# A change to a kernel

A Trainium2 kernel in raw Bass. Each change is traced through the code before it is run; then its result is given, and at the end why.

## The inputs

From the reference program:

~~~python
kernel_name = 'mk_conv_attn_hybrid_d2_conv_nchw384_bd3b13'
~~~

The reference program's inputs, by name, type and shape:

~~~text
x: float32 [8, 384, 32, 32]
L0_conv_norm_w: float32 [384]
L0_conv_in_proj_w: float32 [768, 384]
L0_conv_conv1d_w: float32 [384, 4]
L0_conv_conv1d_b: float32 [384]
L0_conv_x_proj_w: float32 [56, 384]
L0_conv_dt_proj_w: float32 [384, 24]
L0_conv_dt_proj_b: float32 [384]
L0_conv_A_log: float32 [384, 16]
L0_conv_D_param: float32 [384]
L0_conv_out_proj_w: float32 [384, 384]
L0_conv_scale_mod: float32 [1]
L0_conv_dw_w: float32 [384, 3, 3]
L0_conv_dw_b: float32 [384]
L0_conv_res_scale: float32 [1]
L1_attn_Wq: float32 [384, 384]
L1_attn_bq: float32 [384]
L1_attn_Wk: float32 [384, 384]
L1_attn_bk: float32 [384]
L1_attn_Wv: float32 [384, 384]
L1_attn_bv: float32 [384]
L1_attn_Wo: float32 [384, 384]
L1_attn_bo: float32 [384]
L1_ffn_c_fc_1: float32 [1536, 32]
L1_ffn_c_fc_2: float32 [1, 12]
L1_ffn_c_proj_1: float32 [32, 1536]
L1_ffn_c_proj_2: float32 [12, 1]
~~~

## The kernel

This version passes the check below. Parts that the changes do not touch are left out, as marked.

~~~python
from contextlib import ExitStack
import concourse.bass as bass
from concourse import mybir
F32 = mybir.dt.float32
BF16 = mybir.dt.bfloat16
ALU = mybir.AluOpType
ACT = mybir.ActivationFunctionType
AX = mybir.AxisListType.X
NB, C, HH, WW = 8, 384, 32, 32
L = HH * WW
KT = C // 128
HALF = L // 2
NS = 16
NTAP = 4
# ... lines 15 to 20 left out
WP = WW + 2
UP = L + 2 * (NTAP - 1)
ROWS = 2 * NS * KT
DROWS = NS * KT
VK = KT - 1
NG2 = 2 * NS
NHB = 5
YIN = 16 * (2 * NS + 1)
LAG = 2
(V_NW, V_CB, V_DTB, V_D, V_DWB, V_BQ, V_BK, V_BV, V_BO) = range(9)
V_CW, V_DW, V_A = 9, 13, 22
NV = V_A + NS
GROUPS = []
# ... lines 34 to 39 left out
LAST = [max(n for n, grp in enumerate(GROUPS) if any(h == g[0] for g in grp)) for h in range(NH)]
NG = len(GROUPS)
# ... lines 42 to 82 stand in the diff
    with ExitStack() as ctx:
        def sb(name, shape, dt=F32):
            return ctx.enter_context(nc.sbuf_tensor(name, shape, dt))
        def sem(name):
            return ctx.enter_context(nc.semaphore(name))
        vec = sb("vec", [128, KT, NV])
# ... lines 89 to 93 left out
        rs_col, g_col, eps6, eps5, bq_s = tiny[:, 0:1], tiny[:, 1:2], tiny[:, 2:3], tiny[:, 3:4], tiny[:, 4:7]
# ... lines 95 to 107 left out
        delta = [sb("delta", [128, KT, L]), xres]
        du_f = sb("du_f", [128, KT, L])
# ... lines 110 to 112 left out
        hb = [sb(f"hb{i}", [128, L]) for i in range(NHB)]
        b_row = [sb(f"b_row{i}", [128, L]) for i in range(2)]
        c_row = [sb(f"c_row{i}", [128, L]) for i in range(2)]
        narrow = sb("narrow", [128, L])
# ... lines 117 to 123 stand in the diff
        area1 = sb("area1", [128, KT * UP])
        area2 = sb("area2", [128, KT * L])
        prob = sb("prob", [128, L])
        pt = sb("pt", [128, L])
        xr_a, xr_b, xr_rest = pt[:, 0:HALF].bitcast(BF16), pt[:, HALF:L].bitcast(BF16), prob
        def tiled(area):
            return area[:, 0:KT * L].rearrange("p (k t) -> p k t", k=KT)
        ip_w = xn_area[:, 0:KT * 2 * C].rearrange("p (k e) -> p k e", k=KT)
# ... lines 132 to 144 stand in the diff
        q_pad = [t[:, :, :].rearrange("p k c -> p (k c)")[:, 0:L] for t in (w_ko, v_w)]
# ... lines 146 to 158 stand in the diff
            sem(n) for n in ("kept_set", "xn_in", "win_in", "out_dma", "kept_in"))
        kept_add = [sem(f"kept_add{k}") for k in range(KT)]
# ... lines 161 to 172 stand in the diff
        bc_out = [sem(f"bc_out{d}") for d in range(2)]
        b_in = [sem(f"b_in{i}") for i in range(2)]
# ... lines 175 to 178 left out
        ln_mean, ln_xc, ln_sq, ln_var, ln_log, ln_rs, ln_xn = (
            sem(n) for n in ("ln_mean", "ln_xc", "ln_sq", "ln_var", "ln_log", "ln_rs", "ln_xn"))
        pj_ready, pj_evac, s_ready, nmax_ready, p_ready, tr_ready, pt_ready, pv_done, rinv_ready, ctx_ready = (
            sem(n) for n in ("pj_ready", "pj_evac", "s_ready", "nmax_ready", "p_ready", "tr_ready", "pt_ready",
                             "pv_done", "rinv_ready", "ctx_ready"))
        ct_ready, ct_evac, wo_ready, wo_add = (sem(n) for n in ("ct_ready", "ct_evac", "wo_ready", "wo_add"))
        xr_ready, xr_step, fc_ready, h_ready, r_done, r_evac, fo_ready, x2_ready = (
            sem(n) for n in ("xr_ready", "xr_step", "fc_ready", "h_ready", "r_done", "r_evac", "fo_ready",
                             "x2_ready"))
        LOG_EXP = "natural_log_exp_and_others"
        def at(per, b, n):
            v = b * per + n
            return max(v, 0) if isinstance(v, int) else v
        def alone(b):
            return isinstance(b, int) and b == NB
        def scores_bank(b, n):
            return pBC[0] if alone(b) and n % 2 else pS
        def prob_bank(b, half):
# ... lines 197 to 202 stand in the diff
            iteration(0, True, False, True)
            with eng.Fori(1, NB - 1) as b:
# ... lines 205 to 215 left out
        def _(sp):
# ... lines 217 to 247 left out
            def beside_rows(kind, n, b, more):
# ... lines 249 to 259 left out
                elif (kind, n) == ("ctx_t", 5) and more:
                    sp.wait_ge(ct_evac, at(6, a, 6))
                    sp.dma_start(ip_w, w_in.rearrange("(k p) e -> p k e", p=128)).then_inc(win_in, 16)
# ... lines 263 to 272 stand in the diff
                if layer0:
                    sp.dma_start(kept[b], x[b]).then_inc(kept_set, 16)
# ... lines 275 to 319 left out
        def _(pe):
# ... lines 321 to 328 left out
            pe.wait_ge(prep_dve, 1)
            def project(bank, w, cols, src, toks, done):
# ... lines 331 to 343 stand in the diff
                        pe.wait_ge(delta_ready, at(6, b, 3))
                    elif t >= 6:
                        pe.wait_ge(xa_ready, at(6, b, t - 7))
                    for k in range(KT):
                        mm = pe.matmul(pW[:, t % 4, :], ip_w[:, k, 128 * m:128 * m + 128],
                                       xnp[:, k, 1 + 16 * c:17 + 16 * c, 1:1 + WW],
                                       start=(k == 0), stop=(k == KT - 1))
                    mm.then_inc(ip_ready, 1)
# ... lines 352 to 387 left out
            def average(bank, src, toks, done):
                for k in range(KT):
                    mm = pe.matmul(bank, ones_c, src[:, k, toks], start=(k == 0), stop=(k == KT - 1))
                mm.then_inc(done, 1)
            def step_size(b, d, k):
                g = KT * d + k
# ... lines 394 to 405 stand in the diff
                mm.then_inc(dt_ready, 1)
# ... lines 407 to 412 stand in the diff
                        pe.wait_ge(p_ready, at(NG, a, n - 1))
# ... lines 414 to 438 left out
            def item(kind, n, b):
# ... lines 440 to 442 left out
                elif kind == "ln_mean":
# ... lines 444 to 453 stand in the diff
                        pe.wait_ge(ln_sq, at(4, a, 2 * n + c + 1))
                        average(pW[:, 2 * c + 1, :], sq_of[n],
                                slice(c * HALF, (c + 1) * HALF), ln_var)
                elif kind == "proj":
# ... lines 458 to 460 left out
                        pe.wait_ge(k_in, at(16, a, 16))
# ... lines 462 to 470 stand in the diff
                                slice(c * HALF, (c + 1) * HALF), pj_ready)
# ... lines 472 to 552 left out
                elif kind == "mlp_out":
                    pe.wait_ge(r_evac, at(2, a, n + 1))
                    for m in range(KT):
                        mm = pe.matmul(pW[:, m, :], kout_w[:, 128 * m:128 * m + 128],
# ... lines 557 to 572 stand in the diff
                        out_project(b - 1, 0, 2)
                    for k in range(KT):
# ... lines 575 to 591 stand in the diff
                        item(kind, i, b)
            samples(pe, iteration)
        @block.scalar
        def _(act):
# ... lines 596 to 601 left out
            def narrow_copies(b, d):
                act.wait_ge(xd_ready, at(2, b, d + 1))
                act.copy(dtr[d][0:RANK, :], pW[32:56, 0:2, :].rearrange("p b t -> p (b t)")).then_inc(xd_evac, 1)
                act.copy(bc_raw[d], pW[0:32, 0:2, :].rearrange("p b t -> p (b t)")).then_inc(xd_evac, 1)
# ... lines 606 to 613 stand in the diff
                act.wait_ge(sp_abs, at(6, b, 3 * d + k + 1))
                act.activation(soft[d][k][:, :], soft[d][k][:, :], ACT.Exp, scale=-1.0).then_inc(sp_exp, 1)
            def soft_log(b, d, k):
                act.wait_ge(sp_exp, at(6, b, 3 * d + k + 1))
                act.activation(soft[d][k][:, :], soft[d][k][:, :], ACT.Ln, bias=1.0).then_inc(sp_ready, 1)
            def decay(b, r):
                d, k = r // DROWS, r % KT
                n = r % DROWS // KT
                act.wait_ge(m2_done, at(ROWS, b, r - 1))
                if r % DROWS < KT:
# ... lines 624 to 644 stand in the diff
            def copy_u1(b, i):
                act.wait_ge(cv_ready, at(12, b, 7 + i))
                act.activation(uc[1][:, 0, i * HALF:(i + 1) * HALF], pW[:, i % 4, :], ACT.Identity,
                               bias=vec[:, 0, V_CB:V_CB + 1]).then_inc(uc1_raw, 1)
            def silu_u1(b):
                act.wait_ge(uc1_raw, at(2, b, 2))
                act.activation(uc[1][:, 0, :], uc[1][:, 0, :], ACT.Silu).then_inc(uc1_ready, 1)
                for i in range(2, 6):
                    m, c = i // 2, i % 2
                    act.wait_ge(cv_ready, at(12, b, 7 + i))
                    act.activation(uc[1][:, m, c * HALF:(c + 1) * HALF], pW[:, i % 4, :], ACT.Silu,
                                   bias=vec[:, m, V_CB:V_CB + 1]).then_inc(uc1_ready, 1)
            def copy_z(b, t):
# ... lines 658 to 660 left out
                act.copy(zs[:, m, c * HALF:(c + 1) * HALF], pW[:, t % 4, :]).then_inc(ip_evac, 1)
            def silu_z(b):
# ... lines 663 to 668 stand in the diff
                    act.wait_ge(uc_ready, at(6, b, 2 * k + 2))
                    act.wait_ge(op_ready, at(6, b, 0))
                    act.activation(y[:, k, :], uc[0][:, k, :], ACT.Identity, scale=dcol).then_inc(yd_ready, 1)
                else:
# ... lines 673 to 687 stand in the diff
                act.wait_ge(pv_done, at(NG, a, g + 1))
                for t, (h, i, c0) in enumerate(GROUPS[g]):
                    cx = act.activation(ctxk[:, i, DH * h:DH * h + DH], pW[:, 3, DH * t:DH * t + DH], ACT.Identity,
                                        scale=stat[:, 2, st + t:st + t + 1])
# ... lines 692 to 699 left out
            def item(kind, n, b, early):
# ... lines 701 to 713 left out
                elif kind == "step_bc" and early:
                    narrow_copies(b, 1)
# ... lines 716 to 726 stand in the diff
                            act.wait_ge(du_ready, at(6, latest(b), 3))
# ... lines 728 to 734 stand in the diff
                    for c in range(2):
                        act.wait_ge(ln_var, at(4, a, 2 * n + c + 1))
                        act.activation(pW[:, 2 * c + 1, :], pW[:, 2 * c + 1, :], ACT.Ln, bias=eps5).then_inc(ln_log, 1)
                    for c in range(2):
                        act.wait_ge(ln_log, at(4, a, 2 * n + c + 1))
                        act.activation(pW[:, 2 * c + 1, :], pW[:, 2 * c + 1, :], ACT.Exp, scale=-0.5).then_inc(ln_rs, 1)
# ... lines 741 to 752 stand in the diff
                            ev = act.activation(kT[:, m, toks], bank, ACT.Identity, bias=vec[:, m, V_BK:V_BK + 1])
# ... lines 754 to 786 left out
                elif kind == "ctx_t" and not early:
                    m, c = n // 2, n % 2
                    act.wait_ge(ct_ready, at(6, a, n + 1))
                    act.activation(ctxT[:, m, c * HALF:(c + 1) * HALF], pW[:, n % 4, :], ACT.Identity,
                                   bias=vec[:, m, V_BV:V_BV + 1]).then_inc(ct_evac, 1)
                elif kind == "mlp_in" and not early:
# ... lines 793 to 799 stand in the diff
                        act.wait_ge(fc_ready, at(2 * NFG, a, g + 1))
# ... lines 801 to 805 left out
                    else:
                        act.wait_ge(r_done, at(2 * NFG, a, g))
# ... lines 808 to 840 stand in the diff
                    for k in range(KT):
# ... lines 842 to 847 stand in the diff
                    for r, d, n, k in rows():
                        for kind, i in beside(r, layer1, more):
# ... lines 850 to 852 left out
                        for kind, i in beside(r, layer1, more):
                            item(kind, i, b, False)
# ... lines 855 to 863 stand in the diff
                        item(kind, i, b, False)
            samples(act, iteration)
        @block.vector
        def _(dve):
# ... lines 868 to 894 left out
            def soft_sum(b, d, k):
                dve.wait_ge(sp_ready, at(6, b, 3 * d + k + 1))
                if d == 0:
                    dve.wait_ge(da_ready, at(ROWS, b, 0))
# ... lines 899 to 907 stand in the diff
                dve.wait_ge(kept_add[k], at(16, b, 16))
# ... lines 909 to 915 stand in the diff
                    if j == 0:
                        dve.wait_ge(xn_ready, at(3, b, k + 1))
# ... lines 918 to 926 stand in the diff
                dve.wait_ge(op_ready, at(6, b, t + 1))
                dve.wait_ge(kept_in, at(16, b, 16))
                dve.wait_ge(out_dma, at(16, b, 0))
                dve.scalar_tensor_tensor(out=xa[:, m, toks], in0=out_bank(t), scalar=g_col,
                                         in1=xres[:, m, toks], op0=ALU.mult, op1=ALU.add).then_inc(xa_ready, 1)
# ... lines 932 to 944 left out
            def item(kind, n, b, early):
# ... lines 946 to 952 stand in the diff
                            dve.wait_ge(ip_ready, at(12, latest(b), 12))
                        dve.wait_ge(ln_mean, at(4, a, 2 * n + c + 1))
# ... lines 955 to 961 stand in the diff
                        dve.tensor_tensor(lnx_of[n][:, :, toks], lnx_of[n][:, :, toks],
                                          pW[:, 2 * c + 1:2 * c + 2, :].broadcast_to([128, KT, HALF]), ALU.mult)\
# ... lines 964 to 973 left out
                elif (kind == "scores" and early == (n not in CROWDED) and n >= 2
# ... lines 975 to 977 left out
                    dve.wait_ge(p_ready, at(NG, a, g + 1))
# ... lines 979 to 989 stand in the diff
                    dve.tensor_tensor(xr_rest[:, :], pS, xr_a, ALU.subtract).then_inc(xr_step, 1)
                    dve.wait_ge(xr_step, at(5, a, 2))
                    dve.tensor_copy(xr_b, xr_rest[:, :]).then_inc(xr_step, 1)
                    dve.wait_ge(xr_step, at(5, a, 3))
# ... lines 994 to 1009 stand in the diff
                    for k in range(KT):
                        dve.scalar_tensor_tensor(out=xnp[:, k, 1:1 + HH, 1:1 + WW],
                                                 in0=xnext[:, k, :].rearrange("p (h w) -> p h w", w=WW),
                                                 scalar=vec[:, k, V_NW:V_NW + 1],
                                                 in1=rstd[:, :].rearrange("p (h w) -> p h w", w=WW),
                                                 op0=ALU.mult, op1=ALU.mult).then_inc(xn_ready, 1)
# ... lines 1016 to 1037 stand in the diff
                        scan_row(b, r, n, k, d)
                        output_row(b, r, n, k, d)
# ... lines 1040 to 1046 stand in the diff
                else:
                    for kind, i in ALONE:
# ... lines 1049 to 1052 left out
        def _(pool):
# ... lines 1054 to 1064 left out
            def item(kind, n, b, more):
                a = b - 1
                if (kind, n) == ("proj", 14):
                    pool.wait_ge(pj_ready, at(NPJ, a, 12))
                    pool.memset(q_pad[0], 0.0).then_inc(pad_e, 1)
                elif (kind, n) == ("scores", 0):
                    pool.wait_ge(pj_ready, at(NPJ, a, NPJ))
                    pool.memset(q_pad[1], 0.0).then_inc(pad_o, 1)
                elif (kind, n) == ("mlp", 4):
                    if more:
# ... lines 1075 to 1084 stand in the diff
                d, n, k = r // DROWS, r % DROWS // KT, r % KT
                g = NS * d + n
# ... lines 1087 to 1094 left out
            def sum_row(b, q):
# ... lines 1096 to 1102 left out
                else:
                    pool.wait_ge(y_in[k], at(YIN, b, 16 * (q // KT)))
# ... lines 1105 to 1115 stand in the diff
                        pool.dma_start(kept[b][128 * k:128 * k + 128, :], gate[:, k, :], accum_op=ALU.add)\
                            .then_inc(kept_add[k], 16)
# ... lines 1118 to 1150 left out
def kernel(**inputs):
# ... lines 1152 to 1155 left out
    at = {n[8:]: np.asarray(v) for n, v in inputs.items() if n.startswith("L1_attn_")}
# ... lines 1157 to 1177 left out
    for name, a in arrays.items():
        a = np.ascontiguousarray(a)
        feed[f"in_{name}"] = a
        args.append(nc.dram_tensor(f"in_{name}", a.shape, mybir.dt.from_np(a.dtype), kind="ExternalInput").ap())
# ... lines 1182 to 1187 left out
~~~

## The check

Each version is built for the chip and then run in the instruction-level simulator with its race detector on. The run must end, and the outputs must be finite and agree with the reference within bounds. A version can fail by a data race, a semaphore race, a deadlock, NaN or inf, wrong values, a read of memory that it has not written, or a refusal by the build. The simulator fills memory that was never written with NaN and refuses most reads of bytes that still belong to an earlier tile.

## Change 1, to the kernel above

~~~diff
--- before.py
+++ after.py
@@ -42,41 +42,37 @@
 NPJ = 20
 FGRP = 3
 NFG = NF // FGRP
-ITEMS = (
-    [("ln_mean", 0, 0.8), ("ln_var", 0, 0.9), ("ln_scale", 0, 0.765)]
-    + [("proj", t, (0.75, 0.75, 0.75, 0.75)[t // 6]) for t in range(NPJ)]
-    + [x for p in range(NG + 1) for x in (("scores", p, 0.9), ("values", p, 0.9))]
-    + [("ctx_t", g, 0.4) for g in range(6)]
-    + [("wo", t, 0.75) for t in range(6)]
-    + [("ln_mean", 1, 0.8), ("ln_var", 1, 0.9), ("ln_scale", 1, 0.9), ("mlp_in", 0, 1.395), ("mlp_split", 0, 0.7)]
-    + [x for c in range(2) for x in [("mlp", c * (NFG + 1) + q, 1.6 if q < NFG else 1.6) for q in range(NFG + 1)]
-       + [("mlp_out", c, 0.7)]]
-    + [("next_square", 0, 0.8), ("next_mean", 0, 1.0), ("next_norm", 0, 1.0)]
-)
-R0 = 11
-RS = 15
+FRONT = ([("proj", t, 2.0 if t < 12 else 1.6) for t in range(NPJ)]
+         + [x for p in range(NG + 1) for x in (("scores", p, 3.7), ("values", p, 3.7))]
+         + [("ctx_t", g, 0.8) for g in range(6)] + [("next_square", 0, 0.0)] + [("wo", t, 2.0) for t in range(6)])
+R0, R1 = 15, 66
+RS = 12
 STEPS = ([("step_z", n, n) for n in range(3)] + [("step_u", 0, 4), ("step_u", 1, 7), ("step_bc", 0, 9)]
-         + [("step_in", k, 9 + k) for k in range(KT)] + [("step_log", 0, 12)]
-         + [("step_skip", k, 12 + k) for k in range(KT)] + [("step_sum", k, 14 + k) for k in range(KT)]
-         + [("step_du", k, 19 + 2 * k) for k in range(KT)])
-APART = {("ln_var", 0): ("ln_mean", 0), ("ln_var", 1): ("ln_mean", 1), ("scores", 0): ("proj", NPJ - 1),
-         ("mlp_split", 0): ("mlp_in", 0), ("next_square", 0): ("mlp_out", 1)}
-def slots():
-    total = sum(w for _, _, w in ITEMS)
-    out, at = [[(kind, n) for kind, n, row in STEPS if row == r] for r in range(ROWS)], 0.0
-    for kind, n, w in ITEMS:
-        r = min(ROWS - 1, R0 + int(at * (ROWS - R0) / total))
-        if APART.get((kind, n)) in out[r]:
-            r += 1
-            at = (r - R0) * total / (ROWS - R0)
-        out[r].append((kind, n))
-        at += w
+         + [("step_skip", k, 9 + k) for k in range(KT)]
+         + [(kind, k, 15 + 2 * k + more) for k in range(KT) for kind, more in (("step_in", 0), ("step_sum", 1), ("step_copy", 2))])
+def norm(n, r):
+    return [("ln_mean", n, r), ("ln_xc", n, r + (2 if n == 0 else 1))] + [
+        (kind, n, r + (3 if n == 0 else 2) + i) for i, kind in enumerate(("ln_var", "ln_rs", "ln_apply"))]
+def mlp(c, r):
+    return [x for q in range(NFG) for x in (("mlp", c * (NFG + 1) + q, r + 2 * q), ("gelu", c * (NFG + 1) + q, r + 2 * q + 1))] + [
+        ("mlp", c * (NFG + 1) + NFG, r + 2 * NFG), ("mlp_out", c, r + 2 * NFG), ("mlp_add", c, r + 2 * NFG + 1)]
+def spread():
+    left, at, out = sum(w for _, _, w in FRONT), float(R0), []
+    for kind, n, w in FRONT:
+        if (kind, n) == ("scores", 0):
+            at = max(at, out[-1][2] + 1)
+        out.append((kind, n, int(at)))
+        at += w * (R1 - at) / max(left, 1e-9)
+        left -= w
     return out
-SLOTS = slots()
-NEXT = ("next_square", "next_mean", "next_norm")
+PLAN = (norm(0, 9) + spread() + [("next_mean", 0, R1), ("wo_last", 0, R1)] + norm(1, R1 + 1) + [("next_norm", 0, R1 + 3)]
+        + [("mlp_in", 0, R1 + 6), ("mlp_split", 0, R1 + 7), ("next_pads", 0, R1 + 7)]
+        + mlp(0, R1 + 8) + mlp(1, R1 + 18) + [("next_in", t, R1 + 28 + t // 3) for t in range(6)])
+SLOTS = [[(kind, n) for kind, n, row in STEPS + PLAN if row == r] for r in range(ROWS)]
+NEXT = ("next_square", "next_mean", "next_norm", "next_pads", "next_in")
 CROWDED = [n for n in range(1, NG + 1) if any({("values", n - 1), ("scores", n)} <= set(row) for row in SLOTS)]
 STEP = tuple({kind for kind, _, _ in STEPS})
-ALONE = [(kind, n) for kind, n, _ in ITEMS if kind not in NEXT]
+ALONE = [(kind, n) for kind, n, _ in PLAN if kind not in NEXT]
 def beside(r, layer1, more):
     return [(kind, n) for kind, n in SLOTS[r] if kind in STEP or layer1 and (more or kind not in NEXT)]
 def hybrid_block(nc, x, chan, scal, k128, k32, w_in, w_x, w_dt, w_out, wq, wk, wv, wo, fc1, fc2, pr1, pr2, kept, bc_rows, out):
@@ -117,7 +113,7 @@
         dtr = [narrow[32:33 + RANK, :], narrow[96:97 + RANK, :]]
         rr = narrow[64:64 + KI, :]
         fc_raw, fc_part = (t[:, 0:2, :].rearrange("p k t -> p (k t)")[:, 0:FF] for t in (zs, y))
-        early = du_f[:, 0, 0:256]
+        early = c_row[0][:, 0:256]
         xa = sb("xa", [128, KT, L])
         xn_area = sb("xn_area", [128, KT * L])
         area0 = sb("area0", [128, KT * HH * WP + KT * 2 * WP])
@@ -132,13 +128,13 @@
         xnp = area0[:, :].rearrange("p (k h w) -> p k h w", k=KT, h=HH + 2)
         up = area1[:, :].rearrange("p (k t) -> p k t", k=KT)
         uc_f = tiled(area2)
-        xnext, xsq, rstd = tiled(area2), tiled(area1), prob
+        xnext, xsq, rstd = tiled(area2), du_f, prob
         gate = du_f
-        soft = [[hb[0], hb[1], hb[2]], [tiled(area1)[:, k, :] for k in range(KT)]]
+        soft = [[hb[0], hb[1], hb[2]], [prob] * KT]
         uc = [uc_f, uc_b]
         du = [du_f, uc_b]
         xn1, xn2 = tiled(xn_area), tiled(area1)
-        sq_of = [tiled(area0), tiled(area2)]
+        sq_of = [tiled(area0), tiled(area0)]
         lnx_of = [xn1, xn2]
         cd = [v_w[:, :, :].rearrange("p k c -> p (k c)")[:, NTAP * 128 * m:NTAP * 128 * (m + 1)] for m in range(2)]
         cd.append(w_ko[:, :, :].rearrange("p k c -> p (k c)")[:, 0:NTAP * 128])
@@ -146,13 +142,13 @@
         qT, kT, ctxT = tiled(area0), tiled(area1), tiled(area0)
         vtok = area2[:, :].rearrange("p (j c) -> p j c", j=QT)
         ctxk = xn_area[:, :].rearrange("p (j c) -> p j c", j=QT)
-        hid = area0[:, 0:2 * FGRP * HALF].rearrange("p (s f t) -> p s f t", s=2, f=FGRP)
+        hid = du_f[:, :, :].rearrange("p k t -> p (k t)").rearrange("p (s f t) -> p s f t", s=2, f=FGRP)
         pBC = [ctx.enter_context(nc.psum_tensor(f"pBC{i}", [128, L], F32)) for i in range(2)]
         pW = ctx.enter_context(nc.psum_tensor("pW", [128, 4, HALF], F32))
         bc_raw = [pt[64 * d:64 * d + 32, :] for d in range(2)]
         pS = pW[:, 0:2, :].rearrange("p b t -> p (b t)")
         pT = pW[:, 2:4, :].rearrange("p b t -> p (b t)")
-        dt_bank = [pBC[0], pBC[1], pS, pT, pS, pT]
+        dt_bank = [pBC[0], pBC[1], pS, pT, pT, pT]
         consts_in, prep_act, prep_dve, prep_pe, prep_pool, fc_split = (
             sem(n) for n in ("consts_in", "prep_act", "prep_dve", "prep_pe", "prep_pool", "fc_split"))
         kept_set, xn_in, win_in, out_dma, kept_in = (
@@ -161,12 +157,12 @@
         pad_zero, sq_ready, ms_ready, ms_log, rstd_ready, xn_ready, ip_ready, ip_evac = (
             sem(n) for n in ("pad_zero", "sq_ready", "ms_ready", "ms_log", "rstd_ready", "xn_ready", "ip_ready",
                              "ip_evac"))
-        dw_step, dwt_ready, dwp_step, sig_ready, loc_ready, cd_ready, cv_ready, uc_ready, uc1_raw, uc1_ready, zs_ready = (
-            sem(n) for n in ("dw_step", "dwt_ready", "dwp_step", "sig_ready", "loc_ready", "cd_ready", "cv_ready",
+        dw_step, sig_ready, loc_ready, cd_ready, cv_ready, uc_ready, uc1_raw, uc1_ready, zs_ready = (
+            sem(n) for n in ("dw_step", "sig_ready", "loc_ready", "cd_ready", "cv_ready",
                              "uc_ready", "uc1_raw", "uc1_ready", "zs_ready"))
         xd_ready, xd_evac, yd_ready = (sem(n) for n in ("xd_ready", "xd_evac", "yd_ready"))
-        dt_ready, relu_done, sp_abs, sp_exp, sp_ready, delta_ready, du_ready = (
-            sem(n) for n in ("dt_ready", "relu_done", "sp_abs", "sp_exp", "sp_ready", "delta_ready", "du_ready"))
+        dt_ready, sum_ready, sp_abs, sp_exp, sp_ready, delta_ready, du_ready = (
+            sem(n) for n in ("dt_ready", "sum_ready", "sp_abs", "sp_exp", "sp_ready", "delta_ready", "du_ready"))
         da_ready, m1_done, scan_done, m2_done = (
             sem(n) for n in ("da_ready", "m1_done", "scan_done", "m2_done"))
         y_in = [sem(f"y_in{k}") for k in range(KT)]
@@ -197,6 +193,10 @@
             return pBC[1][:, half * HALF:(half + 1) * HALF] if alone(b) else pW[:, 2 + half, :]
         def out_bank(t):
             return pW[:, 2 + t % 2, :]
+        def norms(b):
+            return min(b + 2, NB) if isinstance(b, int) else b + 2
+        def ring(b):
+            return 4 if alone(b) else 2
         def latest(b):
             return min(b, NB - 1) if isinstance(b, int) else b
         def samples(eng, iteration):
@@ -263,10 +263,10 @@
                 elif (kind, n) == ("wo", 5) and not alone(b) and not more:
                     sp.wait_ge(wo_ready, at(6, a, 6))
                     load_weight(k_w, wk, k_in)
-                elif (kind, n) == ("ln_var", 1) and more:
-                    sp.wait_ge(ln_var, at(4, a, 4))
+                elif (kind, n) == ("ctx_t", 0) and more:
+                    sp.wait_ge(pv_done, at(NG, a, NG))
                     load_next(b + 1)
-                elif (kind, n) == ("mlp_out", 1):
+                elif (kind, n) == ("mlp_add", 1):
                     sp.wait_ge(x2_ready, at(2, a, 2))
                     sp.dma_start(out[a].rearrange("(k p) t -> p k t", p=128), xa[:, :, :]).then_inc(out_dma, 16)
             def iteration(b, layer0, layer1, more):
@@ -331,13 +331,14 @@
                 for k in range(KT):
                     mm = pe.matmul(bank, w[:, k, cols], src[:, k, toks], start=(k == 0), stop=(k == KT - 1))
                 mm.then_inc(done, 1)
-            def in_project(b, part):
-                if part == 0:
-                    pe.wait_ge(xn_ready, at(3, b, 3))
-                    pe.wait_ge(rstd_ready, at(1, b, 1))
-                    pe.wait_ge(win_in, 16 if isinstance(b, int) else at(16, b, 0))
-                for t in range(6 * part, 6 * part + 6):
+            def in_project(b, lo, hi):
+                for t in range(lo, hi):
                     m, c = t // 2, t % 2
+                    if t == 0:
+                        pe.wait_ge(xn_ready, at(3, b, 3))
+                        pe.wait_ge(rstd_ready, at(1, b, 1))
+                        pe.wait_ge(win_in, 16 if isinstance(b, int) else at(16, b, 0))
+                        pe.wait_ge(x2_ready, at(2, b - 1, 0))
                     if t % 6 >= 4:
                         pe.wait_ge(ip_evac, at(12, b, t - 3))
                     elif t >= 8:
@@ -394,12 +395,10 @@
                 pe.wait_ge(xd_evac, at(4, b, (1, 1, 2, 4, 4, 4)[g]))
                 if g < 3:
                     pe.wait_ge(m2_done, at(ROWS, b, 0))
-                if g >= 4:
-                    if g == 4:
-                        pe.wait_ge(delta_ready, at(6, b, 3))
-                    else:
-                        pe.wait_ge(relu_done, at(3, b, 1))
-                        pe.wait_ge(sp_abs, at(6, b, 4))
+                if g == KT:
+                    pe.wait_ge(ln_xn, at(4, b - 1, 2))
+                elif g > KT:
+                    pe.wait_ge(delta_ready, at(6, b, g))
                 for c in range(2):
                     mm = pe.matmul(dt_bank[g][:, c * HALF:(c + 1) * HALF], dt_w[d][:, 128 * k:128 * k + 128],
                                    dtr[d][:, c * HALF:(c + 1) * HALF], start=True, stop=True)
@@ -407,6 +406,7 @@
             def scores(b, n):
                 a, bank = b - 1, scores_bank(b, n)
                 pe.wait_ge(pj_evac, at(NPJ, a, NPJ))
+                pe.wait_ge(delta_ready, at(6, latest(b), 6))
                 if alone(b):
                     pe.wait_ge(m2_done, at(ROWS, a, ROWS))
                     if n >= 2:
@@ -444,10 +444,11 @@
                     for c in range(2):
                         if n == 0:
                             pe.wait_ge(xa_ready, at(6, a, 6))
-                            pe.wait_ge(relu_done, at(3, latest(b), 3))
-                            pe.wait_ge(sp_abs, at(6, latest(b), 6))
+                            pe.wait_ge(xd_evac, at(4, latest(b), 4))
+                            pe.wait_ge(uc1_ready, at(5, latest(b), 5))
                         else:
                             pe.wait_ge(wo_add, at(6, a, 6))
+                            pe.wait_ge(ms_log, at(1, norms(b), 0))
                         average(pW[:, 2 * c, :], xa, slice(c * HALF, (c + 1) * HALF), ln_mean)
                 elif kind == "ln_var":
                     for c in range(2):
@@ -462,9 +463,9 @@
                     elif n == 12:
                         pe.wait_ge(v_in, at(16, a, 16))
                     pe.wait_ge(ln_xn, at(4, a, 2))
-                    if n >= 4:
-                        pe.wait_ge(pj_evac, at(NPJ, a, n - 3))
-                    bank = pW[:, n % 4, :]
+                    if n >= ring(b):
+                        pe.wait_ge(pj_evac, at(NPJ, a, n + 1 - ring(b)))
+                    bank = pW[:, n % ring(b), :]
                     if n < 12:
                         m, c = n % 6 // 2, n % 2
                         project(bank, (q_w, k_w)[n // 6], slice(128 * m, 128 * m + 128), xn1,
@@ -557,16 +558,18 @@
                                        rr[:, n * HALF:(n + 1) * HALF], start=True, stop=True)
                     mm.then_inc(fo_ready, 1)
                 elif kind == "next_mean":
-                    pe.wait_ge(x2_ready, at(2, b, 0))
+                    pe.wait_ge(wo_add, at(6, b - 1, 4))
                     pe.wait_ge(xd_evac, at(4, b + 1, 0))
                     pe.wait_ge(sq_ready, at(3, b + 1, 3))
                     for c in range(2):
-                        average(pW[:, c, :], xsq, slice(c * HALF, (c + 1) * HALF), ms_ready)
+                        average(pW[:, 2 + c, :], xsq, slice(c * HALF, (c + 1) * HALF), ms_ready)
+                elif kind == "next_in":
+                    in_project(b + 1, n, n + 1)
             def iteration(b, layer0, layer1, more):
                 if layer0:
                     if isinstance(b, int) and b == 0:
                         item("next_mean", 0, -1)
-                        in_project(0, 0)
+                        in_project(0, 0, 6)
                     causal(b, 0)
                     steps_in(b, 0)
                     if layer1:
@@ -575,17 +578,16 @@
                         step_size(b, 0, k)
                     if layer1:
                         out_project(b - 1, 2, 6)
-                    in_project(b, 1)
+                    in_project(b, 6, 12)
                     causal(b, 1)
                     steps_in(b, 1)
                     for r, d, n, k in rows():
                         for kind, i in beside(r, layer1, more):
                             item(kind, i, b)
-                    if more:
-                        if not layer1:
-                            item("next_mean", 0, b)
-                        in_project(b + 1, 0)
-                    else:
+                    if more and not layer1:
+                        item("next_mean", 0, b)
+                        in_project(b + 1, 0, 6)
+                    if not more:
                         out_project(b, 0, 6)
                 else:
                     for kind, i in ALONE:
@@ -606,8 +608,8 @@
             def soft_abs(b, d, k):
                 if d == 0:
                     act.wait_ge(delta_ready, at(6, b, 0))
-                else:
-                    act.wait_ge(cv_ready, at(12, b, 12))
+                elif k:
+                    act.wait_ge(sum_ready, at(3, b, k))
                 act.wait_ge(dt_ready, at(6, b, 3 * d + k + 1))
                 act.activation(soft[d][k][:, :], dt_bank[KT * d + k][:, :], ACT.Abs).then_inc(sp_abs, 1)
             def soft_exp(b, d, k):
@@ -624,21 +626,12 @@
                     act.wait_ge(delta_ready, at(6, b, 3 * d + k + 1))
                 act.activation(pBC[r % 2][:, :], delta[d][:, k, :], ACT.Exp,
                                scale=vec[:, k, V_A + n:V_A + n + 1]).then_inc(da_ready, 1)
-            def tap(b, j):
-                if j == 0:
-                    act.wait_ge(xn_ready, at(3, b, 3))
-                    act.wait_ge(m1_done, at(ROWS, b, 0))
-                    for k in range(KT):
-                        act.wait_ge(y_in[k], at(YIN, b, 0))
-                if j > 2:
-                    act.wait_ge(dwp_step, at(8, b, j - 2))
-                win = xnp[:, VK, j // 3:j // 3 + HH, j % 3:j % 3 + WW]
-                dst = gate[:, VK, :] if j == 0 else hb[3 + j % 2][:, :]
-                act.activation(dst.rearrange("p (h w) -> p h w", w=WW), win, ACT.Identity,
-                               bias=vec[:, VK, V_DWB:V_DWB + 1] if j == 0 else 0.0,
-                               scale=vec[:, VK, V_DW + j:V_DW + j + 1]).then_inc(dwt_ready, 1)
             def silu_u(b, i):
                 m, c = i // 2, i % 2
+                if i == 0:
+                    act.wait_ge(m1_done, at(ROWS, b, 0))
+                    for k in range(KT):
+                        act.wait_ge(y_in[k], at(YIN, b, 0))
                 act.wait_ge(cv_ready, at(12, b, i + 1))
                 act.activation(uc[0][:, m, c * HALF:(c + 1) * HALF], pW[:, (i + 2) % 4, :], ACT.Silu,
                                bias=vec[:, m, V_CB:V_CB + 1]).then_inc(uc_ready, 1)
@@ -663,6 +656,10 @@
                 act.wait_ge(ip_evac, at(12, b, 12))
                 for m in range(KT):
                     act.activation(zs[:, m, :], zs[:, m, :], ACT.Silu).then_inc(zs_ready, 1)
+            def gates(b, lo, hi):
+                for k in range(lo, hi):
+                    act.wait_ge(dw_step, at(9 * KT, b, 17 + k if k < 2 else 27))
+                    act.activation(gate[:, k, :], gate[:, k, :], ACT.Sigmoid).then_inc(sig_ready, 1)
             def skip(b, d, k):
                 dcol = vec[:, k, V_D:V_D + 1]
                 if d == 0:
@@ -673,15 +670,11 @@
                     act.wait_ge(uc1_ready, at(5, b, 5))
                     act.wait_ge(y_in[(RS + k - NHB) % KT], at(YIN, b, 16 * ((RS + k - NHB) // KT + 1)))
                     act.activation(hb[(RS + k) % NHB][:, :], uc[1][:, k, :], ACT.Identity, scale=dcol).then_inc(yd_ready, 1)
-            def copy_u(b):
-                for t in range(6):
-                    m, c = t // 2, t % 2
-                    act.wait_ge(ip_ready, at(12, b, t + 1))
-                    act.wait_ge(pad_zero, at(6, b, 6))
-                    act.copy(up[:, m, NTAP - 1 + c * HALF:NTAP - 1 + (c + 1) * HALF], pW[:, t % 4, :])\
-                        .then_inc(ip_evac, 1)
-                    if t >= 3:
-                        tap(b, t - 3)
+            def copy_u(b, t):
+                m, c = t // 2, t % 2
+                act.wait_ge(ip_ready, at(12, b, t + 1))
+                act.wait_ge(pad_zero, at(6, b, 6))
+                act.copy(up[:, m, NTAP - 1 + c * HALF:NTAP - 1 + (c + 1) * HALF], pW[:, t % 4, :]).then_inc(ip_evac, 1)
             def scale_ctx(b, g):
                 a, st = b - 1, 2 * (g % 2)
                 act.wait_ge(rinv_ready, at(NG, a, g + 1))
@@ -716,11 +709,11 @@
                 elif kind == "step_in" and not early:
                     soft_abs(b, 1, n)
                     soft_exp(b, 1, n)
+                    soft_log(b, 1, n)
+                elif kind == "step_copy" and early:
+                    act.wait_ge(du_ready, at(6, b, 4 + n))
                     act.wait_ge(xa_ready, at(6, b, 0))
-                    act.activation(delta[1][:, n, :], dt_bank[KT + n][:, :], ACT.Relu).then_inc(relu_done, 1)
-                elif kind == "step_log" and not early:
-                    for k in range(KT):
-                        soft_log(b, 1, k)
+                    act.copy(delta[1][:, n, :], dt_bank[KT + n][:, :]).then_inc(delta_ready, 1)
                 elif kind == "ln_var" and early:
                     for c in range(2):
                         if n == 0:
@@ -728,7 +721,7 @@
                         act.wait_ge(ln_xc, at(4, a, 2 * n + c + 1))
                         toks = slice(c * HALF, (c + 1) * HALF)
                         act.activation(sq_of[n][:, :, toks], lnx_of[n][:, :, toks], ACT.Square).then_inc(ln_sq, 1)
-                elif kind == "ln_scale" and early:
+                elif kind == "ln_rs" and not early:
                     if n == 0:
                         act.wait_ge(bc_out[0], at(16, latest(b), 16))
                         act.wait_ge(bc_out[1], at(16, latest(b), 16))
@@ -741,12 +734,10 @@
                 elif kind == "proj" and not early:
                     act.wait_ge(pj_ready, at(NPJ, a, n + 1))
                     act.wait_ge(ln_var, at(4, a, 2))
-                    bank = pW[:, n % 4, :]
+                    bank = pW[:, n % ring(b), :]
                     if n < 12:
                         m, c = n % 6 // 2, n % 2
                         toks = slice(c * HALF, (c + 1) * HALF)
-                        if n >= 6:
-                            act.wait_ge(delta_ready, at(6, latest(b), 6))
                         if n < 6:
                             ev = act.activation(qT[:, m, toks], bank, ACT.Identity, bias=bq_s[:, m:m + 1], scale=0.125)
                         else:
@@ -793,7 +784,7 @@
                     act.wait_ge(xr_ready, at(2, a, 2))
                     act.wait_ge(pv_done, at(NG, a, NG))
                     act.copy(xr_a, pS).then_inc(xr_step, 1)
-                elif kind == "mlp" and not early:
+                elif kind == "gelu" and not early or kind == "mlp" and n % (NFG + 1) == NFG and not early:
                     c, q = n // (NFG + 1), n % (NFG + 1)
                     g = c * NFG + q
                     if q < NFG:
@@ -808,33 +799,29 @@
                         act.copy(rr[:, c * HALF:(c + 1) * HALF], pW[0:KI, 3, :]).then_inc(r_evac, 1)
                 elif kind == "next_square" and early:
                     act.wait_ge(xn_in, at(16, b + 1, 16))
-                    act.wait_ge(xr_ready, at(2, b, 0))
-                    act.wait_ge(cv_ready, at(12, b + 1, 0))
+                    act.wait_ge(m1_done, at(ROWS, b, DROWS) if not isinstance(b, int) or b >= 0 else 0)
                     for k in range(KT):
                         act.activation(xsq[:, k, :], xnext[:, k, :], ACT.Square).then_inc(sq_ready, 1)
                 elif kind == "next_mean" and not early:
                     act.wait_ge(ms_ready, at(2, b + 1, 2))
                     act.wait_ge(tr_ready, at(2 * NG, b, 0))
-                    act.activation(rstd[:, :], pS, ACT.Ln, bias=eps6).then_inc(ms_log, 1)
+                    act.activation(rstd[:, :], pT, ACT.Ln, bias=eps6).then_inc(ms_log, 1)
                     act.wait_ge(ms_log, at(1, b + 1, 1))
                     act.activation(rstd[:, :], rstd[:, :], ACT.Exp, scale=-0.5).then_inc(rstd_ready, 1)
+                elif kind == "next_in" and not early:
+                    copy_u(b + 1, n)
             def iteration(b, layer0, layer1, more):
                 if layer0:
                     if isinstance(b, int) and b == 0:
                         act.preload_act_table_set(LOG_EXP)
                         item("next_square", 0, -1, True)
                         item("next_mean", 0, -1, False)
-                        copy_u(0)
+                        for t in range(6):
+                            copy_u(0, t)
                     for i in range(6):
                         silu_u(b, i)
-                        tap(b, 3 + i)
+                    gates(b, 0, 2)
                     narrow_copies(b, 0)
-                    for k in range(KT):
-                        if k < VK:
-                            act.wait_ge(dw_step, at(9 * VK, b, 8 * VK + k + 1))
-                        else:
-                            act.wait_ge(dwp_step, at(8, b, 8))
-                        act.activation(gate[:, k, :], gate[:, k, :], ACT.Sigmoid).then_inc(sig_ready, 1)
                     act.preload_act_table_set(LOG_EXP)
                     for k in range(KT):
                         soft_abs(b, 0, k)
@@ -842,6 +829,8 @@
                         soft_exp(b, 0, k)
                     for k in range(KT):
                         soft_log(b, 0, k)
+                    gates(b, 2, 3)
+                    act.preload_act_table_set(LOG_EXP)
                     for k in range(KT):
                         skip(b, 0, k)
                     decay(b, 0)
@@ -855,9 +844,9 @@
                     if more and not layer1:
                         item("next_square", 0, b, True)
                         item("next_mean", 0, b, False)
+                        for t in range(6):
+                            copy_u(b + 1, t)
                     silu_z(b)
-                    if more:
-                        copy_u(b + 1)
                 else:
                     for kind, i in ALONE:
                         item(kind, i, b, True)
@@ -899,9 +888,14 @@
                     dve.scalar_tensor_tensor(out=delta[0][:, k, :], in0=dt_bank[k][:, :], scalar=0.0,
                                              in1=soft[0][k][:, :], op0=ALU.max, op1=ALU.add).then_inc(delta_ready, 1)
                 else:
-                    dve.wait_ge(relu_done, at(3, b, k + 1))
-                    dve.tensor_tensor(delta[1][:, k, :], delta[1][:, k, :], soft[1][k][:, :], ALU.add)\
-                       .then_inc(delta_ready, 1)
+                    dve.wait_ge(dt_ready, at(6, b, 4 + k))
+                    bank = dt_bank[KT + k]
+                    dve.scalar_tensor_tensor(out=bank[:, :], in0=bank[:, :], scalar=0.0, in1=soft[1][k][:, :],
+                                             op0=ALU.max, op1=ALU.add).then_inc(sum_ready, 1)
+            def times_u1(b, k):
+                dve.wait_ge(sum_ready, at(3, b, k + 1))
+                dve.wait_ge(yd_ready, at(6, b, 6))
+                dve.tensor_tensor(du[1][:, k, :], dt_bank[KT + k][:, :], uc[1][:, k, :], ALU.mult).then_inc(du_ready, 1)
             def times_u(b, k):
                 dve.wait_ge(delta_ready, at(6, b, k + 1))
                 dve.wait_ge(m1_done, at(ROWS, b, 0))
@@ -909,7 +903,7 @@
                 dve.tensor_tensor(du[0][:, k, :], delta[0][:, k, :], uc[0][:, k, :], ALU.mult).then_inc(du_ready, 1)
             def depthwise(b, lo, hi):
                 for step in range(lo, hi):
-                    j, k = step // VK, step % VK
+                    j, k = (step // 2, step % 2) if step < 18 else (step - 18, 2)
                     win = xnp[:, k, j // 3:j // 3 + HH, j % 3:j % 3 + WW]
                     acc = gate[:, k, :].rearrange("p (h w) -> p h w", w=WW)
                     w = vec[:, k, V_DW + j:V_DW + j + 1]
@@ -918,9 +912,14 @@
                         dve.tensor_scalar(acc, win, w, vec[:, k, V_DWB:V_DWB + 1], ALU.mult, ALU.add)\
                            .then_inc(dw_step, 1)
                     else:
-                        dve.wait_ge(dw_step, at(9 * VK, b, step - VK + 1))
+                        dve.wait_ge(dw_step, at(9 * KT, b, step - 1 if k < 2 else step))
                         dve.scalar_tensor_tensor(out=acc, in0=win, scalar=w, in1=acc, op0=ALU.mult,
                                                  op1=ALU.add).then_inc(dw_step, 1)
+            def local(b, k):
+                dve.wait_ge(sig_ready, at(3, b, k + 1))
+                acc = gate[:, k, :].rearrange("p (h w) -> p h w", w=WW)
+                dve.scalar_tensor_tensor(out=acc, in0=acc, scalar=rs_col, in1=xnp[:, k, 1:1 + HH, 1:1 + WW],
+                                         op0=ALU.mult, op1=ALU.mult).then_inc(loc_ready, 1)
             def finish(b, t):
                 m, c = t // 2, t % 2
                 toks = slice(c * HALF, (c + 1) * HALF)
@@ -946,7 +945,8 @@
                 a = b - 1
                 if kind == "step_sum" and not early:
                     soft_sum(b, 1, n)
-                elif kind == "ln_mean" and not early:
+                    times_u1(b, n)
+                elif kind == "ln_xc" and not early:
                     for c in range(2):
                         toks = slice(c * HALF, (c + 1) * HALF)
                         if n == 0:
@@ -955,7 +955,7 @@
                         dve.tensor_tensor(lnx_of[n][:, :, toks], xa[:, :, toks],
                                           pW[:, 2 * c:2 * c + 1, :].broadcast_to([128, KT, HALF]),
                                           ALU.subtract).then_inc(ln_xc, 1)
-                elif kind == "ln_scale" and not early:
+                elif kind == "ln_apply" and not early:
                     for c in range(2):
                         toks = slice(c * HALF, (c + 1) * HALF)
                         dve.wait_ge(ln_rs, at(4, a, 2 * n + c + 1))
@@ -979,11 +979,12 @@
                     if g >= 2:
                         dve.wait_ge(ctx_ready, at(NG, a, g - 1))
                     dve.reciprocal(stat[:, 2, st:st + nt], stat[:, 1, st:st + nt]).then_inc(rinv_ready, 1)
-                elif kind == "wo" and not early:
-                    m, c = n // 2, n % 2
+                elif kind == "wo" and n and not early or kind == "wo_last" and not early:
+                    t = n - 1 if kind == "wo" else 5
+                    m, c = t // 2, t % 2
                     toks = slice(c * HALF, (c + 1) * HALF)
-                    dve.wait_ge(wo_ready, at(6, a, n + 1))
-                    dve.scalar_tensor_tensor(out=xa[:, m, toks], in0=pW[:, n % 4, :], scalar=vec[:, m, V_BO:V_BO + 1],
+                    dve.wait_ge(wo_ready, at(6, a, t + 1))
+                    dve.scalar_tensor_tensor(out=xa[:, m, toks], in0=pW[:, t % 4, :], scalar=vec[:, m, V_BO:V_BO + 1],
                                              in1=xa[:, m, toks], op0=ALU.add, op1=ALU.add).then_inc(wo_add, 1)
                 elif kind == "mlp_split" and not early:
                     dve.wait_ge(xr_step, at(5, a, 1))
@@ -994,16 +995,17 @@
                     dve.tensor_copy(xr_a[3 * KI:4 * KI, :], xr_b[3 * KI:4 * KI, :]).then_inc(xr_step, 1)
                     dve.tensor_tensor(xr_b[0:KI, :], xr_rest[0:KI, :], xr_b[0:KI, :], ALU.subtract)\
                        .then_inc(xr_step, 1)
-                elif kind == "mlp_out" and not early:
+                elif kind == "mlp_add" and not early:
                     toks = slice(n * HALF, (n + 1) * HALF)
                     dve.wait_ge(fo_ready, at(2, a, n + 1))
                     dve.wait_ge(wo_add, at(6, a, 6))
                     dve.tensor_tensor(xa[:, :, toks], xa[:, :, toks], pW[:, 0:3, :], ALU.add).then_inc(x2_ready, 1)
-                elif kind == "next_norm" and early:
-                    dve.wait_ge(r_done, at(2 * NFG, b, 0))
-                    dve.wait_ge(ms_ready, at(2, b + 1, 2))
+                elif kind == "next_pads" and not early:
+                    for border in (up[:, :, 0:NTAP - 1], up[:, :, UP - NTAP + 1:UP]):
+                        dve.memset(border, 0.0).then_inc(pad_zero, 1)
+                elif kind == "next_norm" and not early:
                     for border in (xnp[:, :, 0, :], xnp[:, :, HH + 1, :], xnp[:, :, 1:1 + HH, 0:1],
-                                   xnp[:, :, 1:1 + HH, WW + 1:WP], up[:, :, 0:NTAP - 1], up[:, :, UP - NTAP + 1:UP]):
+                                   xnp[:, :, 1:1 + HH, WW + 1:WP]):
                         dve.memset(border, 0.0).then_inc(pad_zero, 1)
                     dve.wait_ge(rstd_ready, at(1, b + 1, 1))
                     dve.wait_ge(loc_ready, at(3, b + 1, 0))
@@ -1016,22 +1018,23 @@
             def iteration(b, layer0, layer1, more):
                 if layer0:
                     if isinstance(b, int) and b == 0:
-                        item("next_norm", 0, -1, True)
-                    depthwise(b, 0, 18)
-                    for k in range(KT):
-                        dve.wait_ge(sig_ready, at(3, b, k + 1))
-                        acc = gate[:, k, :].rearrange("p (h w) -> p h w", w=WW)
-                        dve.scalar_tensor_tensor(out=acc, in0=acc, scalar=rs_col, in1=xnp[:, k, 1:1 + HH, 1:1 + WW],
-                                                 op0=ALU.mult, op1=ALU.mult).then_inc(loc_ready, 1)
+                        item("next_pads", 0, -1, False)
+                        item("next_norm", 0, -1, False)
+                    depthwise(b, 0, 22)
+                    local(b, 0)
+                    depthwise(b, 22, 24)
+                    local(b, 1)
+                    depthwise(b, 24, 27)
+                    for k in range(KT):
+                        if k == 2:
+                            local(b, 2)
+                        elif layer1:
+                            finish(b - 1, k)
+                        soft_sum(b, 0, k)
+                        times_u(b, k)
                     if layer1:
-                        for t in range(3):
+                        for t in range(2, 6):
                             finish(b - 1, t)
-                    for k in range(KT):
-                        if layer1:
-                            finish(b - 1, 3 + k)
-                        soft_sum(b, 0, k)
-                    for k in range(KT):
-                        times_u(b, k)
                     for r, d, n, k in rows():
                         for kind, i in beside(r, layer1, more):
                             item(kind, i, b, True)
@@ -1040,7 +1043,8 @@
                         for kind, i in beside(r, layer1, more):
                             item(kind, i, b, False)
                     if more and not layer1:
-                        item("next_norm", 0, b, True)
+                        item("next_pads", 0, b, False)
+                        item("next_norm", 0, b, False)
                     if not more:
                         for t in range(6):
                             finish(b, t)
@@ -1075,10 +1079,6 @@
                         pool.wait_ge(s_ready, at(NG, a, NG))
                         pool.wait_ge(wo_ready, at(6, a, 6))
                         diagonals()
-                elif kind == "step_du":
-                    pool.wait_ge(delta_ready, at(6, b, 4 + n))
-                    pool.wait_ge(yd_ready, at(6, b, 6))
-                    pool.tensor_tensor(du[1][:, n, :], delta[1][:, n, :], uc[1][:, n, :], ALU.mult).then_inc(du_ready, 1)
             def row_of(q):
                 return q if q < RS else q - KT if q >= RS + KT else None
             def input_row(b, q, r):
@@ -1105,11 +1105,6 @@
                 pool.dma_start(y[:, k, :], hb[q % NHB][:, :], accum_op=ALU.add).then_inc(y_in[k], 16)
             def iteration(b, layer0, layer1, more):
                 if layer0:
-                    for j in range(1, 9):
-                        pool.wait_ge(dwt_ready, at(9, b, j + 1))
-                        pool.wait_ge(dwp_step, at(8, b, j - 1))
-                        pool.tensor_tensor(gate[:, VK, :], gate[:, VK, :], hb[3 + j % 2][:, :], ALU.add)\
-                            .then_inc(dwp_step, 1)
                     pool.wait_ge(kept_set, at(16, b, 16))
                     for k in range(KT):
                         pool.wait_ge(loc_ready, at(3, b, k + 1))
~~~

### Trace

1. Hunks in order.
- Schedule: `ITEMS` and `slots()` are replaced by fixed rows: `R0, R1 = 15, 66`, `RS = 12`, `norm`, `mlp`, `spread`, `PLAN`.
- Buffers: `early` moves to `c_row[0]`; `xsq` from area1 to `du_f`; `soft[1]` becomes `prob`; `sq_of[1]` from area2 to area0; `hid` from area0 to `du_f`; `dt_bank[4]` from `pS` to `pT`.
- Semaphores: `dwt_ready`, `dwp_step` and `relu_done` go; `sum_ready` comes.
- SP: the next load moves to `("ctx_t", 0)`, the output DMA to `("mlp_add", 1)`.
- PE: `in_project(lo, hi)`, new waits in `step_size` and `scores`, `ring(b)` for projections, `next_mean` on banks 2 and 3, `next_in`.
- ACT: `tap` goes; `gates`, the `step_copy` item, per-tile `copy_u` and `gelu` come.
- DVE: all 27 depthwise steps, `local`, `times_u1`, `ln_xc`, `ln_apply`, `wo_last`, `mlp_add`, `next_pads`, and `next_norm` with fewer waits.
- Pool: the `step_du` branch and the tap adds go.

2. Do the depthwise counts still meet? `j, k = (step // 2, step % 2) if step < 18 else (step - 18, 2)`. Step 2 is (j=1, k=0); its predecessor is step 0, count 1, and the wait is `step - 1` = 1. Step 17 (k=1) follows step 15, count 16, and waits 16. Step 26 (k=2) follows step 25, count 26, and waits 26. `gates` waits 17, 18 and 27, the counts after the last tap of each k. The DVE issues 22 steps, `local(b, 0)`, two more, `local(b, 1)`, then three. Sigmoids 0 and 1 need only counts 17 and 18, so nothing circles. Sigmoid 2 follows the softplus logs on ACT and needs count 27, which the DVE reaches before its first `soft_sum`. The counts agree.

3. Does the direction 1 softplus chain circle? Rows are `step_in` k at 15+2k, `step_sum` at 16+2k, `step_copy` at 17+2k. For k=0 PE fills `pT`, ACT puts |x| in `prob`, and the DVE forms the sum in place (`sum_ready` 1) and then `du_ready` 4. At row 17 the early `step_copy` waits `du_ready` 4 and brings `delta_ready` to 4; PE g=4 waits `delta_ready` 4, and ACT's late `soft_abs` waits `sum_ready` 1. For k=2 the values are 5 and 2. The single `prob` is rewritten only after the sum has read it. PE g=3 waits `ln_xn` at 2 of block b-1, produced at row 9+3+2 = 14, before row 15; for b=0 the bound clamps to zero. This chain is live and ordered.

4. Does `hid` fit in `du_f`? 2·3·512 = 3072 elements equals KT·L = 3·1024. `next_square` writes `xsq` there after `m1_done` 48, the last direction 0 read of `du[0]`. PE's `next_mean` at row 66 reads it; the gelu writes start at row 75 behind `fc_ready`, from matmuls PE issues later. The Trainium skill's TensorE page states that matmuls start and complete in program order, so `fc_ready` follows the `xsq` reads. The next block's `gate` writes follow `mlp_add`, which waits `fo_ready`, behind the `hid` reads. That closes.

5. Rows at the tail. `norm(1, R1 + 1)` gives `ln_mean` 67, `ln_xc` 68, `ln_var` 69, `ln_rs` 70, `ln_apply` 71. `("next_norm", 0, R1 + 3)` is row 69. `mlp(0, 74)` covers rows 74 to 83, `mlp(1, 84)` rows 84 to 93, and `next_in` rows 94 and 95. All are below ROWS = 96.

6. What does row 69 touch in area0? `sq_of = [tiled(area0), tiled(area0)]`, so `sq_of[1]` is columns 0 to 3071 of area0. `xnp` is all of area0, 3·34·34 = 3468 columns. At row 69 ACT early writes `act.activation(sq_of[n][:, :, toks], lnx_of[n][:, :, toks], ACT.Square).then_inc(ln_sq, 1)`, PE reads it with `average(pW[:, 2 * c + 1, :], sq_of[n], ...)` after `ln_sq`, and the DVE late runs `next_norm`: `dve.memset(border, 0.0)` on xnp's borders, then three `scalar_tensor_tensor` writes of xnp's interior.

7. Is there an order between them? The printed waits of `next_norm` are `rstd_ready` at 1 of b+1 and `loc_ready` at 0 of b+1, both after the memsets. `rstd_ready` comes from ACT's late `next_mean` at row 66, before the squares. `loc_ready` is the DVE's own. The removed `r_done` and `ms_ready` waits are not replaced by one on `ln_var`. The DVE's only later wait on this norm is `ln_rs`, in `ln_apply` at row 71, two rows after `next_norm`.

8. Could row work order it indirectly? `decay(b, 0)` precedes ACT's row loop and the loop holds early items, then a decay, then late items; the exact decay line is left out. A live pipeline that primes decay 0 issues decay r+1 in row r, so scan row 69 needs decay 69, issued in ACT row 68 before the squares. Even if row 69's own decay followed the squares, it would order only ACT's writes, not PE's reads: PE waits `ln_sq` and signals `ln_var`, and nothing the DVE waits on before `next_norm` follows `ln_var`. Rows 67 and 68 give only `ln_mean`, which precedes the squares. The ACT-to-DVE direction is open as well: ACT's Square waits only `ln_xc` at 3 and 4, raised by the DVE at row 68, so the memsets may come before or after.

9. When does it run? `next_norm` needs `more` and `norm(1)` needs `layer1`: every trip of the `Fori(1, NB - 1)` loop has both, b = 1 to 6. In block 0 layer1 is false, and `next_norm` runs alone behind `rstd_ready`. So block 0 does not meet it; the first loop trip does.

10. Remaining places, briefly. `next_pads` at row 73 writes area1 borders, over `xn2`; it follows `mlp_split`, whose `xr_step` wait comes behind ACT's `xr_ready` 2, after PE's `mlp_in` reads. `load_next` at `ctx_t` 0 overwrites `vtok` only after `pv_done` NG. The `wo` evacuations lag one row, with `wo_last` for t=5, so `wo_add` still reaches 6. No earlier hang shows.

11. Weighing: area0 holds the squares of the second layer norm and the next block's `xnp` in the same row, with no semaphore from PE's variance reads to the DVE's writes. The missing edge exists on every schedule; wrong variances would be a consequence but the detector should report the unordered access first. The forecast is a data race on area0 in the first loop trip.

Verdict before the run: it fails with a data race (chance of passing: 5 in 100).

### Result

The version failed with a data race.

~~~text
RaceCondition: Single-core race (core 0)
WRITE(area0) without proper synchronization with prior op READ(area0) which is PE instruction #930, but this WRITE is only synchronized with PE instructions through #929.
Prior Instruction I-2940 :  PE Matmult wait:S[ln_sq]>=R[PE_tmp_2937] out=[dt.float32@pW_set+512:[[2048, 128], [1, 512]]] in=[dt.float32@area0_set:[[3468, 128], [1, 512]], dt.float32@consts_set+128:[[256, 128], [1, 128]]] start_tensor_calc=True stop_tensor_calc=False tile_size=(128, 128) tile_position=(0, 0) 
Current Instruction I-10467 : DVE Memset out=[dt.float32@area0_set:[[3468, 128], [1156, 3], [1, 34]]] mode=Const constant=0  update:S[pad_zero]++1
~~~

## Trying a fix

Steps 6 and 7 found it. The message's READ is PE I-2940, #930, the first `ln_var` matmul into `pW_set+512`; the WRITE is DVE I-10467, the first `xnp` border memset, ordered only through #929. All four `ln_var` counts must precede the memsets.

~~~diff
--- before.py
+++ after.py
@@ -1005,4 +1005,5 @@
                         dve.memset(border, 0.0).then_inc(pad_zero, 1)
                 elif kind == "next_norm" and not early:
+                    dve.wait_ge(ln_var, at(4, a, 4))
                     for border in (xnp[:, :, 0, :], xnp[:, :, HH + 1, :], xnp[:, :, 1:1 + HH, 0:1],
                                    xnp[:, :, 1:1 + HH, WW + 1:WP]):
~~~

`ln_var` 4 of block a follows every PE read of `sq_of[1]`, and through `ln_sq` every ACT square, so memsets and interior writes are both covered. For b = -1 and 0 the count clamps to zero. Deadlock is unlikely: the squares need only row 68's `ln_xc`, and the next `ln_var` increments follow a later DVE `ln_xc`. The main risk is a second fault in the many other moved buffers or left-out lines. Chance of passing: 77 in 100.

The patched version passed the check.

The run confirms that the one wait closes the race, and the check finds no second fault; the patched version was not run on a chip. It cures: count 4 of `ln_var` follows PE's last read of the squares, and PE's `ln_sq` waits bring ACT's writes along. It gives up an overlap that the shared area0 forbids. The rows and the rest of the change stay, and the printed code shows no other place to mend.

## Why change 1 failed

A buffer that another engine reads may be refilled only behind a count raised after its last read, by the reader or by work ordered behind it; being in the same row, or later in another engine's row, orders nothing. This follows from the model in which engines meet only at semaphores.

Before the change `sq_of[1]` was area2, and `next_norm` waited on `r_done` and `ms_ready` ahead of its memsets.

On a chip the variances could come out wrong: the Trainium skill's architecture page says engines run in parallel and unsynced access to the same memory is a real hazard (not run).

The trace in hindsight. The forecast was right. Steps 6 and 7 decided it, and the patched version, which adds only the missing wait, passed. Step 10's "lag one row" is not shown: `t = n - 1 if kind == "wo" else 5` lags one item, and whether that is one row depends on NG, whose value is not printed. Step 9's "behind `rstd_ready`" holds only for the interior writes: the memsets of `next_norm` come before that wait, as step 7 says. Step 5's "rows 74 to 83" needs NFG = 4, also left out. Step 8 rests on left-out lines for the decay order and the DVE's scan rows, and step 9 on the left-out loop call; the message settles the PE half of step 8. The trip number and the reverse ACT-to-DVE order stay unshown by the message.

To carry over. When a change moves a scratch tensor onto a buffer that another engine refills, or moves or strips that refill's waits, check that the refill is ordered, by its own wait or through a chain of waits, after the scratch's last write and last read.
